# Filler matmuls on TensorE at the attention, feed-forward and tree-sum waits

A Trainium2 kernel in raw Bass, reviewed for correctness before it was run.

## The reference

~~~python
import numpy as np
import jax
import jax.numpy as jnp
def _softmax(x, axis=-1):
    return jax.nn.softmax(x, axis=axis)
def _gelu(x):
    return jax.nn.gelu(x, approximate=True)
def _silu(x):
    return jax.nn.silu(x)
def _sigmoid(x):
    return jax.nn.sigmoid(x)
def _layernorm(x, axis=-1, eps=1e-05):
    m = jnp.mean(x, axis=axis, keepdims=True)
    v = jnp.var(x, axis=axis, keepdims=True)
    return (x - m) / jnp.sqrt(v + eps)
def _scatter_add(tgt, idx, src, axis=0):
    return tgt.at[idx].add(src)
def _segment_sum(src, seg, n):
    return jax.ops.segment_sum(src, seg, n)
kernel_name = 'mk_seq_preln_d2_jaxref_r4_fa5cc8'
def setup_inputs(seed: int=0):
    np.random.seed(seed)
    _w = jnp.asarray
    def _L0_attn_setup():
        import jax, jax.numpy as jnp
        import numpy as np
        HIDDEN = 256
        HEADS = 16
        HEAD_DIM = HIDDEN // HEADS
        BLOCK = 256
        B, S = (1, 1024)
        def _ring_attention(q, k, v, block, scale):
            b, h, s, d = q.shape
            nb = s // block
            kb = jnp.moveaxis(k.reshape(b, h, nb, block, d), 2, 0)
            vb = jnp.moveaxis(v.reshape(b, h, nb, block, d), 2, 0)
            def step(carry, kv):
                num, den = carry
                k_blk, v_blk = kv
                s_blk = jnp.einsum('bhqd,bhkd->bhqk', q, k_blk) * scale
                m = jnp.max(s_blk, axis=-1, keepdims=True)
                e = jnp.exp(s_blk - m)
                num = num + jnp.einsum('bhqk,bhkd->bhqd', e, v_blk)
                den = den + jnp.sum(e, axis=-1, keepdims=True)
                return ((num, den), None)
            init = (jnp.zeros_like(q), jnp.zeros((b, h, s, 1), dtype=q.dtype))
            (num, den), _ = jax.lax.scan(step, init, (kb, vb))
            return num / den
        key = jax.random.key(seed)
        k0, k1, k2, k3, k4 = jax.random.split(key, 5)
        w_scale = 0.02
        return {'hidden_states': jax.random.normal(k0, (B, S, HIDDEN), dtype=jnp.float32), 'w_q': jax.random.normal(k1, (HIDDEN, HIDDEN), dtype=jnp.float32) * w_scale, 'w_k': jax.random.normal(k2, (HIDDEN, HIDDEN), dtype=jnp.float32) * w_scale, 'w_v': jax.random.normal(k3, (HIDDEN, HIDDEN), dtype=jnp.float32) * w_scale, 'w_o': jax.random.normal(k4, (HIDDEN, HIDDEN), dtype=jnp.float32) * w_scale}
    _L0_attn_in = _L0_attn_setup()
    def _L0_ffn_setup():
        import jax, jax.numpy as jnp
        import numpy as np
        def _bitlinear(x, w_latent):
            scale = jax.lax.stop_gradient(jnp.clip(jnp.mean(jnp.abs(w_latent), axis=1, keepdims=True), 1e-05, None))
            tern = jnp.clip(jnp.round(w_latent / scale), -1.0, 1.0)
            w = w_latent + jax.lax.stop_gradient(tern - w_latent)
            return x @ (w * scale).T
        key = jax.random.key(seed)
        ks = jax.random.split(key, 6)
        dim, hidden, rank = (256, 1024, 16)
        B, S = (4, 1024)
        x = jax.random.normal(ks[0], (B, S, dim), dtype=jnp.float32)
        w_fc = 0.02 * jax.random.normal(ks[1], (hidden, dim), dtype=jnp.float32)
        w_proj = 0.02 * jax.random.normal(ks[2], (dim, hidden), dtype=jnp.float32)
        u = 0.02 * jax.random.normal(ks[3], (hidden, rank), dtype=jnp.float32)
        v = 0.02 * jax.random.normal(ks[4], (rank, dim), dtype=jnp.float32)
        fast_b = jax.random.normal(ks[5], (rank, rank), dtype=jnp.float32)
        gate = jnp.float32(0.05)
        return {'x': x, 'fast_b': fast_b, 'w_fc': w_fc, 'w_proj': w_proj, 'u': u, 'v': v, 'gate': gate}
    _L0_ffn_in = _L0_ffn_setup()
    def _L1_attn_setup():
        import jax, jax.numpy as jnp
        import numpy as np
        EMBED = 256
        HEADS = 16
        HEAD_DIM = EMBED // HEADS
        key = jax.random.key(seed)
        k1, k2, k3, k4, k5 = jax.random.split(key, 5)
        scale = 1.0 / np.sqrt(EMBED)
        return {'x': jax.random.normal(k1, (4, 512, EMBED), dtype=jnp.float32), 'qkv_w': jax.random.uniform(k2, (3 * EMBED, EMBED), minval=-scale, maxval=scale, dtype=jnp.float32), 'qkv_b': jax.random.uniform(k3, (3 * EMBED,), minval=-scale, maxval=scale, dtype=jnp.float32), 'out_w': jax.random.uniform(k4, (EMBED, EMBED), minval=-scale, maxval=scale, dtype=jnp.float32), 'out_b': jax.random.uniform(k5, (EMBED,), minval=-scale, maxval=scale, dtype=jnp.float32)}
    _L1_attn_in = _L1_attn_setup()
    def _L1_ffn_setup():
        import jax, jax.numpy as jnp
        import numpy as np
        DIM = 256
        DEPTH = 7
        PAR = 8
        N_NODES = 2 ** (DEPTH + 1) - 1
        WIDTH = PAR * N_NODES
        key = jax.random.key(seed)
        k1, k2, k3, k4 = jax.random.split(key, 4)
        init_k = float(np.sqrt(1.0 / DIM))
        init_k2 = float(np.sqrt(1.0 / ((DEPTH + 1) * PAR)))
        oldx = jax.random.normal(k1, (4, 512, DIM), dtype=jnp.float32)
        W_in = jax.random.uniform(k2, (WIDTH, DIM), jnp.float32, -init_k, init_k)
        b_in = jax.random.uniform(k3, (WIDTH,), jnp.float32, -init_k, init_k)
        W_out = jax.random.uniform(k4, (DIM, WIDTH), jnp.float32, -init_k2, init_k2)
        return {'oldx': oldx, 'W_in': W_in, 'b_in': b_in, 'W_out': W_out}
    _L1_ffn_in = _L1_ffn_setup()
    _d = {'L0_attn_hidden_states': _L0_attn_in['hidden_states'], 'L0_attn_w_q': _L0_attn_in['w_q'], 'L0_attn_w_k': _L0_attn_in['w_k'], 'L0_attn_w_v': _L0_attn_in['w_v'], 'L0_attn_w_o': _L0_attn_in['w_o'], 'L0_ffn_fast_b': _L0_ffn_in['fast_b'], 'L0_ffn_w_fc': _L0_ffn_in['w_fc'], 'L0_ffn_w_proj': _L0_ffn_in['w_proj'], 'L0_ffn_u': _L0_ffn_in['u'], 'L0_ffn_v': _L0_ffn_in['v'], 'L0_ffn_gate': _L0_ffn_in['gate'], 'L1_attn_qkv_w': _L1_attn_in['qkv_w'], 'L1_attn_qkv_b': _L1_attn_in['qkv_b'], 'L1_attn_out_w': _L1_attn_in['out_w'], 'L1_attn_out_b': _L1_attn_in['out_b'], 'L1_ffn_W_in': _L1_ffn_in['W_in'], 'L1_ffn_b_in': _L1_ffn_in['b_in'], 'L1_ffn_W_out': _L1_ffn_in['W_out']}
    _x0 = _d['L0_attn_hidden_states']
    _d['L0_attn_hidden_states'] = jax.random.normal(jax.random.fold_in(jax.random.key(seed), 1), (16, 512, 256), dtype=_x0.dtype)
    del _x0
    return _d
def reference(L0_attn_hidden_states, L0_attn_w_q, L0_attn_w_k, L0_attn_w_v, L0_attn_w_o, L0_ffn_fast_b, L0_ffn_w_fc, L0_ffn_w_proj, L0_ffn_u, L0_ffn_v, L0_ffn_gate, L1_attn_qkv_w, L1_attn_qkv_b, L1_attn_out_w, L1_attn_out_b, L1_ffn_W_in, L1_ffn_b_in, L1_ffn_W_out):
    def _L0_attn_ref(hidden_states, w_q, w_k, w_v, w_o):
        import jax, jax.numpy as jnp
        import numpy as np
        HIDDEN = 256
        HEADS = 16
        HEAD_DIM = HIDDEN // HEADS
        BLOCK = 256
        B, S = (1, 1024)
        def _ring_attention(q, k, v, block, scale):
            b, h, s, d = q.shape
            nb = s // block
            kb = jnp.moveaxis(k.reshape(b, h, nb, block, d), 2, 0)
            vb = jnp.moveaxis(v.reshape(b, h, nb, block, d), 2, 0)
            def step(carry, kv):
                num, den = carry
                k_blk, v_blk = kv
                s_blk = jnp.einsum('bhqd,bhkd->bhqk', q, k_blk) * scale
                m = jnp.max(s_blk, axis=-1, keepdims=True)
                e = jnp.exp(s_blk - m)
                num = num + jnp.einsum('bhqk,bhkd->bhqd', e, v_blk)
                den = den + jnp.sum(e, axis=-1, keepdims=True)
                return ((num, den), None)
            init = (jnp.zeros_like(q), jnp.zeros((b, h, s, 1), dtype=q.dtype))
            (num, den), _ = jax.lax.scan(step, init, (kb, vb))
            return num / den
        b, s, _ = hidden_states.shape
        q = (hidden_states @ w_q).reshape(b, s, HEADS, HEAD_DIM).transpose(0, 2, 1, 3)
        k = (hidden_states @ w_k).reshape(b, s, HEADS, HEAD_DIM).transpose(0, 2, 1, 3)
        v = (hidden_states @ w_v).reshape(b, s, HEADS, HEAD_DIM).transpose(0, 2, 1, 3)
        scale = HEAD_DIM ** (-0.5)
        out = _ring_attention(q, k, v, BLOCK, scale)
        out = out.transpose(0, 2, 1, 3).reshape(b, s, HIDDEN)
        return out @ w_o
    def _L0_ffn_ref(x, fast_b, w_fc, w_proj, u, v, gate):
        import jax, jax.numpy as jnp
        import numpy as np
        def _bitlinear(x, w_latent):
            scale = jax.lax.stop_gradient(jnp.clip(jnp.mean(jnp.abs(w_latent), axis=1, keepdims=True), 1e-05, None))
            tern = jnp.clip(jnp.round(w_latent / scale), -1.0, 1.0)
            w = w_latent + jax.lax.stop_gradient(tern - w_latent)
            return x @ (w * scale).T
        h = _bitlinear(x, w_fc) + gate * (x @ v.T @ fast_b.T @ u.T)
        r = jnp.maximum(h, 0.0)
        return _bitlinear(r * r, w_proj)
    def _L1_attn_ref(x, qkv_w, qkv_b, out_w, out_b):
        import jax, jax.numpy as jnp
        import numpy as np
        EMBED = 256
        HEADS = 16
        HEAD_DIM = EMBED // HEADS
        b, n, _ = x.shape
        qkv = (jnp.einsum('bne,fe->bnf', x, qkv_w) + qkv_b).reshape(b, n, 3, HEADS, HEAD_DIM)
        q, k, v = (qkv[:, :, 0], qkv[:, :, 1], qkv[:, :, 2])
        scores = jnp.einsum('bnhd,bmhd->bhnm', q, k) / jnp.sqrt(jnp.float32(HEAD_DIM))
        attn = jax.nn.softmax(scores, axis=-1)
        out = jnp.einsum('bhnm,bmhd->bnhd', attn, v).reshape(b, n, EMBED)
        return jnp.einsum('bne,fe->bnf', out, out_w) + out_b
    def _L1_ffn_ref(oldx, W_in, b_in, W_out):
        import jax, jax.numpy as jnp
        import numpy as np
        DIM = 256
        DEPTH = 7
        PAR = 8
        N_NODES = 2 ** (DEPTH + 1) - 1
        WIDTH = PAR * N_NODES
        x = oldx.reshape(-1, DIM)
        B = x.shape[0]
        logits = x @ W_in.T + b_in
        decisions = (logits > 0).astype(jnp.int32).reshape(B, PAR, N_NODES)
        acts = jax.nn.silu(logits).reshape(B, PAR, N_NODES)
        current = jnp.zeros((B, PAR), dtype=jnp.int32)
        dmap = jax.nn.one_hot(current, N_NODES, dtype=acts.dtype)
        for d in range(DEPTH):
            cur_platform = 2 ** d - 1
            next_platform = 2 ** (d + 1) - 1
            moves = jnp.take_along_axis(decisions, current[..., None], axis=2)[..., 0]
            current = (current - cur_platform) * 2 + moves + next_platform
            dmap = dmap + jax.nn.one_hot(current, N_NODES, dtype=acts.dtype)
        masked = acts * jax.lax.stop_gradient(dmap)
        out = masked.reshape(B, WIDTH) @ W_out.T
        return out.reshape(oldx.shape)
    x = L0_attn_hidden_states
    x = x + _L0_attn_ref(_layernorm(x, axis=-1), L0_attn_w_q, L0_attn_w_k, L0_attn_w_v, L0_attn_w_o)
    x = x + _L0_ffn_ref(_layernorm(x, axis=-1), L0_ffn_fast_b, L0_ffn_w_fc, L0_ffn_w_proj, L0_ffn_u, L0_ffn_v, L0_ffn_gate)
    x = x + _L1_attn_ref(_layernorm(x, axis=-1), L1_attn_qkv_w, L1_attn_qkv_b, L1_attn_out_w, L1_attn_out_b)
    x = x + _L1_ffn_ref(_layernorm(x, axis=-1), L1_ffn_W_in, L1_ffn_b_in, L1_ffn_W_out)
    return x
_drawn_inputs = setup_inputs
def setup_inputs(seed=0):
    import zlib
    import numpy as np
    out = dict(_drawn_inputs(seed))
    spreads = {}
    factors = {'L0_attn_w_q': 8.0,
     'L0_attn_w_k': 8.0,
     'L0_attn_w_v': 3.416,
     'L0_attn_w_o': 3.425,
     'L0_ffn_fast_b': 8.0,
     'L0_ffn_u': 8.0,
     'L0_ffn_v': 8.0,
     'L1_attn_qkv_b': 8.0,
     'L1_attn_out_b': 8.0,
     'L1_ffn_b_in': 6.837}
    for name, (base, spread) in spreads.items():
        noise = np.random.default_rng([zlib.crc32(name.encode()), seed]).standard_normal(out[name].shape)
        drawn = base * np.exp(spread * noise) if base else spread * noise
        out[name] = jnp.asarray(drawn.astype(out[name].dtype))
    for name, factor in factors.items():
        out[name] = (out[name] * factor).astype(out[name].dtype)
    return out
~~~

## The kernel before

This version passed the check below.

Parts that the change does not touch are left out, as marked.

~~~python
import concourse.bass as bass
from concourse import mybir
from contextlib import ExitStack
import numpy as np
F32 = mybir.dt.float32
F16 = mybir.dt.float16
ACT = mybir.ActivationFunctionType
ALU = mybir.AluOpType
AX = mybir.AxisListType
P = 128
B, S, D = 16, 512, 256
T = S // P
KD = D // P
H = 16
HD = D // H
HH = P // HD
G = 4
NG = H // G
QSCALE = HD ** -0.5
BLK = 256
F0 = 1024
M0 = F0 // P
PAR, DEPTH = 8, 7
NODES = 2 ** (DEPTH + 1) - 1
INNER = 2 ** DEPTH - 1
LEAVES = NODES - INNER
EPS = 1e-5
RANK = 16
HI, LO = 0, 1
QPART = [HI, HI, LO]
KPART = [HI, LO, HI]
SLOTS = len(QPART)
WS = 64.0
HALF = 64
MROW = SLOTS * HD
NMR = 3 * (S // BLK)
KROWS = MROW + NMR
PAIR = 2
PAIRS = B // PAIR
PHASES = 8
ATT = {0: 0, 1: 1, 4: 2, 5: 3}
NATT = len(ATT)
UNITS = PAIR * M0
TREES = PAIR * PAR
LEAD = 7
ROWS = G * NMR
def build(nc, t, out):
    ctx = ExitStack()
    with ctx:
        def sb(name, shape, dt=F32):
            return ctx.enter_context(nc.sbuf_tensor(name, shape, dt))
        def sem(name):
            return ctx.enter_context(nc.semaphore(name))
# ... lines 54 to 59 left out
        wo = [sb(f"wo{l}", [P, 2, KD, D], F16) for l in range(2)]
        wfc = sb("wfc", [P, 2, KD, F0], F16)
        wpt = sb("wpt", [P, M0, D], F16)
        sclb = sb("sclb", [P, 2, D])
# ... lines 64 to 72 left out
        idf = sb("idf", [P, P])
        idb = sb("idb", [P, P], F16)
        gate = sb("gate", [P, 1])
        qst = sb("qst", [P, PAIR, H // 2, S], F16)
# ... lines 77 to 120 left out
        ps = ctx.enter_context(nc.psum_tensor("ps", [P, 8, S], F32))
# ... lines 122 to 186 left out
        loads = [
            (raw_fc, t["wfcT"].rearrange("(k p) n -> p k n", p=P)),
            (raw_pr, t["wprT"].rearrange("(k p) n -> p k n", p=P)),
            (fbs, t["fast_b"]), (uTs, t["uT"]), (vs, t["v"]), (gate[:], t["gate"]),
            (idf[:], t["idf"]), (idb[:], t["idb"].bitcast(F16)),
            *((raw_attn[:, i], w.rearrange("(k p) n -> p k n", p=P)) for i, w in enumerate(
                (t["wq0"], t["wk0"], t["wv0"], t["wo0"], t["wqkvT"][:, 0:D], t["wqkvT"][:, D:2 * D], t["wqkvT"][:, 2 * D:3 * D], t["wo1T"]))),
# ... lines 194 to 200 left out
        ALL_IN = 16 * (len(loads) - PAIR)
        w_parts = [(raw_attn[:, 4 * l + i], w[l][:, HI], w[l][:, LO]) for l in range(2) for i, w in enumerate((wq, wk, wv, wo))]
        w_parts += [
            (raw_in, *(win[:, p].rearrange("p k a n -> p k (a n)") for p in (HI, LO))),
            (raw_out[0:INNER, :, 0, :], wout[0:INNER, HI, :, 0, :], wout[0:INNER, LO, :, 0, :]),
            (raw_out[0:LEAVES, :, 1, :], wout[0:LEAVES, HI, :, 1, :], wout[0:LEAVES, LO, :, 1, :]),
            (raw_fc, wfc[:, HI], wfc[:, LO]),
        ]
        TERN = 18
        NORM = {0: 0, 1: 1, 2: 2, 4: 3, 3: 4, 5: 5, 6: 6, 7: 7}
        DONE = {0: 0, 2: 1, 1: 2, 3: 3, 4: 4, 5: 5, 6: 6, 7: 7}
        T_BANK = {0: (7, 6), 1: (6, 7), 2: (1, 7), 3: (6, 7), 4: (0, 1), 5: (6, 7), 6: (1, 7), 7: (7, 6)}
        Q_BANK = {0: (6, 7, 6, 7), 1: (7, 7, 7, 7), 4: (0, 1, 6, 7), 5: (7, 7, 7, 7)}
        V_BANK = {0: (6, 7), 1: (7, 7), 4: (0, 1), 5: (7, 7)}
        N_BANK = {0: (7, 7, 7, 7), 1: (7, 0, 1, 7), 4: (7, 7, 7, 7), 5: (7, 6, 7, 6)}
        A_BANK = {0: (7, 0), 1: (0, 1), 4: (7, 0), 5: (7, 6)}
        P_BANK = {0: (1, 0), 1: (7, 6), 4: (1, 0), 5: (7, 6)}
        FFN = {2: 0, 3: 1, 6: 2, 7: 3}
        NFFN = len(FFN)
        def group_at(ph, g):
            return NG if ph % 2 and g == 0 else g
        def nat_h(ph):
            return h2 if ph == 1 else h[:]
        row_bank = bank[7].bitcast(F16)[0:ROWS]
        def sel_at(a, leaf):
            return bank[leaf if a < TREES - 4 else 6 + leaf]
        @block.sync
        def _(sp):
# ... lines 229 to 240 left out
            def stack_up(n, ai, c):
                hf, (dst, slots) = c // 2, ((qst, QPART), (kst, KPART))[c % 2]
                for part in (HI, LO):
                    sp.wait_ge((qk_hi, qk_lo)[part], n * 4 + (c + 1))
                    for s in range(SLOTS):
# ... lines 246 to 267 left out
            for b in range(PAIRS):
                more = b + 1 < PAIRS
                for ai in range(NATT):
                    n = b * NATT + ai
                    if ai % 2 == 0:
# ... lines 273 to 279 left out
                        rows_up(n + 1, ai + 1, 0)
                    else:
                        for g in range(1, NG):
                            rows_up(n, ai, g)
# ... lines 284 to 307 left out
        def _(pool):
# ... lines 309 to 315 left out
            def qk_low(n, c):
                pool.wait_ge(qk_sb, n * 4 + (c + 1))
                nc.gpsimd.tensor_tensor(parts[:, LO, c, :], qk[:, c % 2, :], parts[:, HI, c, :], ALU.subtract).then_inc(qk_lo, 1)
            def split_maxima(n, l, g):
                u, k = g % 2, n * (4 * NG) + 4 * g
                pool.wait_ge(max_rd, n * (H * T) + (g + 1) * (G * T))
                a = nmax[:, u] if l == 0 else nmax[:, u, :, 0:1, :].to_broadcast([P, T * 2, 2, 2])
                nc.gpsimd.tensor_tensor(np_[:, u, :, 0], a, zero[:].to_broadcast([P, T * 2, 2, 2]), ALU.add).then_inc(msplit, 1)
                pool.wait_ge(msplit, k + 1)
# ... lines 325 to 418 left out
        def _(act):
# ... lines 420 to 429 left out
            def hT_high(b, ph, k):
                act.wait_ge(hT_ps, (b * PHASES + NORM[ph]) * KD + (k + 1))
                nc.scalar.activation(hT[ph % 2][:, HI, k, :], bank[T_BANK[ph][k]], ACT.Copy).then_inc(hT_hi, 1)
            def qk_read(n, ph, c):
                l = ph // 4
                act.wait_ge(qk_ps, n * 4 + (c + 1))
                scale = (1.0 if c % 2 else QSCALE) / WS
                bias = bqk[:, c:c + 1] if l else 0.0
                src = bank[Q_BANK[ph][c]]
                nc.scalar.activation(parts[:, HI, c, :], src, ACT.Identity, scale=scale, bias=bias).then_inc(qk_hi, 1)
                if c >= 2:
                    act.wait_ge(qk_lo, n * 4 + (c - 1))
# ... lines 442 to 454 left out
            def attn_high(n, ph, k):
                act.wait_ge(aT_ps, n * KD + (k + 1))
                nc.scalar.activation(hT[ph % 2][:, HI, k, :], bank[A_BANK[ph][k]], ACT.Copy).then_inc(aT_hi, 1)
            def exps(b, ph, s, hf):
                n, g = b * NATT + ATT[ph], s // G
# ... lines 460 to 465 left out
            def attention_even(b, ph):
                n, nxt = b * NATT + ATT[ph], ph + 1
                for s in range(H):
# ... lines 469 to 472 left out
                    if s % G == 1:
                        row_read(*((n, (s + 3) // G) if s < 13 else (n + 1, 0)))
                    if s in (1, 2):
                        hT_high(b, nxt, s - 1)
# ... lines 477 to 515 left out
            for b in range(PAIRS):
# ... lines 517 to 552 left out
                for a in range(TREES):
                    for leaf, rows in ((1, LEAVES), (0, INNER)):
                        if leaf:
                            act.wait_ge(lg_ps, b * (2 * TREES) + (2 * a + 2))
                            if a >= 2:
                                act.wait_ge(masked_sb, b * (2 * TREES) + 2 * (a - 1))
                        else:
                            act.wait_ge(dec_sb, b * TREES + (a + 1))
                        nc.scalar.activation(actv[0:rows, a % 2, leaf, :], bank[2 + leaf][0:rows], ACT.Silu, scale=1.0 / WS,
# ... lines 562 to 588 left out
        def _(dve):
# ... lines 590 to 658 left out
            def hT_low(b, ph, k):
                dve.wait_ge(hT_hi, (b * PHASES + NORM[ph]) * KD + (k + 1))
                nc.vector.tensor_tensor(hT[ph % 2][:, LO, k, :], bank[T_BANK[ph][k]], hT[ph % 2][:, HI, k, :], ALU.subtract).then_inc(hT_lo, 1)
            def values(n, ph, j):
                dve.wait_ge(v_ps, n * 2 + (j + 1))
# ... lines 664 to 667 left out
            def maxima(n, l, e, tts):
                u, half, slot = e // G % 2, e % 2, e % G // 2
                for tt in tts:
                    dve.wait_ge(max_ps, n * (H * T) + (T * e + tt + 1))
                    if l == 0:
                        nc.vector.tensor_reduce(nmax[:, u, 2 * tt + half, :, slot], bank[tt % 2].rearrange("p (a s) -> p a s", s=BLK),
                                                AX.X, ALU.max, negate=True).then_inc(max_rd, 1)
                    else:
                        nc.vector.tensor_reduce(nmax[:, u, 2 * tt + half, 0, slot:slot + 1], bank[tt % 2],
                                                AX.X, ALU.max, negate=True).then_inc(max_rd, 1)
            def natural(n, ph, tt):
                nat = bank[N_BANK[ph][tt]].rearrange("p (a c) -> p a c", c=2 * HD)
# ... lines 680 to 685 left out
            def attn_low(n, ph, k):
                dve.wait_ge(aT_hi, n * KD + (k + 1))
                nc.vector.tensor_tensor(hT[ph % 2][:, LO, k, :], bank[A_BANK[ph][k]], hT[ph % 2][:, HI, k, :], ALU.subtract).then_inc(aT_lo, 1)
            def attn_residual(b, ph, half):
                q = ph % 2
# ... lines 691 to 713 left out
            def attention_even(b, ph):
                n, l, nxt = b * NATT + ATT[ph], ph // 4, ph + 1
                for s in range(H):
                    ahead = (n, l, s + LEAD) if s + LEAD < H else (n + 1, l, s + LEAD - H)
                    maxima(*ahead, (0, 1))
                    if s == 0 and l:
# ... lines 720 to 866 left out
        def _(pe):
            mm = nc.tensor.matmul
            pe.wait_ge(w_in, ALL_IN)
            pe.wait_ge(ones_set, 4)
            pe.wait_ge(abs_done, 1)
            for j in range(2):
                for k in range(KD):
                    i = mm(bank[j], onesf, wabs[:, k * F0 + j * S:k * F0 + (j + 1) * S], start=k == 0, stop=k == KD - 1)
                i.then_inc(mean_ps, 1)
            pe.wait_ge(abs_done, 2)
            for k in range(M0):
                i = mm(bank[2][:, 0:D], onesp, wabs[:, k * D:(k + 1) * D], start=k == 0, stop=k == M0 - 1)
            i.then_inc(mean_ps, 1)
            for j in range(2):
                mm(bank[4 + j][0:RANK], fbs, uTs[:, j * S:(j + 1) * S], start=True, stop=True).then_inc(g1_ps, 1)
            pe.wait_ge(g1_sb, 1)
            pe.wait_ge(tern, 1)
            for k in range(KD):
                for j in range(2):
                    mm(bank[[0, 6][k] + j], vs[:, k * P:(k + 1) * P], g1[:, j * S:(j + 1) * S],
                       start=True, stop=True).then_inc(low_ps, 1)
            pe.wait_ge(w_lo, len(w_parts))
            pe.wait_ge(krows_in, 32)
            PRODUCTS = ((HI, HI), (LO, HI), (HI, LO))
            def by_weight(out_ps, w, col, width, src, arrive=None):
                for k in range(KD):
                    if arrive:
                        arrive(k)
                    for i, (a, c) in enumerate(PRODUCTS):
                        ins = mm(out_ps, w[:, a, k, col:col + width], src[:, c, k, :], start=k + i == 0, stop=k == KD - 1 and i == 2)
                return ins
            def by_token(out_ps, w, tt, src):
                for k in range(KD):
                    for i, (a, c) in enumerate(PRODUCTS):
                        ins = mm(out_ps, src[:, c, k, tt * P:(tt + 1) * P], w[:, a, k, :], start=k + i == 0, stop=k == KD - 1 and i == 2)
                return ins
            def transposed(b, ph, k):
# ... lines 904 to 909 left out
                pe.wait_ge(hT_hi, (b * PHASES + NORM[ph]) * KD + (k + 1))
                pe.wait_ge(hT_lo, (b * PHASES + NORM[ph]) * KD + (k + 1))
            def qk_unit(n, ph, c, part=None):
                l, out_ps = ph // 4, bank[Q_BANK[ph][c]]
                for k in range(KD):
                    if part in (None, k):
                        for i, (a, d) in enumerate(PRODUCTS):
                            ins = mm(out_ps, (wq, wk)[c % 2][l][:, a, k, c // 2 * P:c // 2 * P + P], hT[ph % 2][:, d, k, :],
                                     start=k + i == 0, stop=k == KD - 1 and i == 2)
                if part in (None, KD - 1):
                    ins.then_inc(qk_ps, 1)
            def v_unit(n, ph, j, part=None):
                l = ph // 4
                for i in range(2):
                    if part in (None, i):
                        ins = by_token(bank[V_BANK[ph][j]][:, i * D:(i + 1) * D], wv[l], 2 * j + i, hT[ph % 2])
                if part in (None, 1):
                    ins.then_inc(v_ps, 1)
            def maxima(n, ai, e, tt, first=True):
                v = T * e + tt
                if first and e % (2 * G) == 0 and tt == 0:
                    pe.wait_ge(stack[e // (2 * G)], n * (16 * 4 * SLOTS) + 16 * 4 * SLOTS)
                if first or v >= 2:
                    pe.wait_ge(max_rd, n * (H * T) + (v - 1))
                lo, hi = e % 2 * HALF, e % 2 * HALF + MROW
                mm(bank[tt % 2], qst[lo:hi, ai % 2, e // 2, tt * P:(tt + 1) * P], kst[lo:hi, ai % 2, e // 2, :],
                   start=True, stop=True).then_inc(max_ps, 1)
            def maxima_rows(n, g):
                pe.wait_ge(msplit, n * (4 * NG) + 4 * (g + 1))
                for tt in range(T):
                    i = nc.tensor.transpose(row_bank[:, tt * P:(tt + 1) * P], npart[:, g % 2, tt, :], idb[:])
                i.then_inc(mrow_ps, 1)
            def scores(n, ai, s, kt):
                lo, hi = s % 2 * HALF, s % 2 * HALF + KROWS
                i = mm(bank[2 + kt], kst[lo:hi, ai % 2, s // 2, kt * P:(kt + 1) * P], qst[lo:hi, ai % 2, s // 2, :], start=True, stop=True)
                if kt % 2:
                    i.then_inc(exp_ps, 1)
            def weighted(n, ai, g, kt):
                if kt == 0 and not (ai == 0 and g == 0):
                    pe.wait_ge(oT_sb, n * NG + g)
                if kt == 0 and g == 0:
                    pe.wait_ge(v_sb, n * 2 + 2)
                pe.wait_ge(exp_rd, n * (2 * H) + (2 * (G * g + G - 1) + kt // 2 + 1))
                for j in range(G):
                    i = mm(bank[6][32 * j:32 * j + 32], vn[:, ai % 2, kt, G * g + j, :], probs[:, g % 2, kt, j, :],
                           start=kt == 0, stop=kt == T - 1)
                i.then_inc(pv_step, 1)
            def natural(n, ph, tt):
                for g in range(NG):
                    i = nc.tensor.transpose(bank[N_BANK[ph][tt]][:, g * P:(g + 1) * P], oT[:, group_at(ph, g), tt * P:(tt + 1) * P], idf[:])
                i.then_inc(nat_ps, 1)
            def attn_T(n, ph, k):
                for tt in range(T):
                    i = nc.tensor.transpose(bank[A_BANK[ph][k]][:, tt * P:(tt + 1) * P], nat_h(ph)[:, tt, k * P:(k + 1) * P], idf[:])
                i.then_inc(aT_ps, 1)
            def projected(n, ph, half):
                for i in range(2):
                    ins = by_token(bank[P_BANK[ph][half]][:, i * D:(i + 1) * D], wo[ph // 4], 2 * half + i, hT[ph % 2])
                ins.then_inc(proj_ps, 1)
            def pair_of_tiles(b, ph, n, ahead, s, hf):
                for kt in (2 * hf, 2 * hf + 1):
                    if ahead:
                        maxima(*ahead, kt)
                    if kt % 2 == 0:
                        if s == 0:
                            if ph % 2:
                                pe.wait_ge(exp_rd, n * (2 * H) + (hf - 1))
                            if ph == 4 and hf:
                                pe.wait_ge(scl_mul, b * (2 * PAIR) + 2 * PAIR)
                        else:
                            pe.wait_ge(exp_rd, n * (2 * H) + (2 * s + hf - 1))
                    scores(n, ATT[ph], s, kt)
            def attention_even(b, ph):
                ai, nxt = ATT[ph], ph + 1
                n = b * NATT + ai
                for s in range(H):
                    ahead = (n, ai, s + LEAD) if s + LEAD < H else (n + 1, ai + 1, s + LEAD - H)
                    if s % G == 0:
                        g = s // G
                        pe.wait_ge(mstack[g % 2], n * (2 * 32) + 32 * (g // 2 + 1))
                    pair_of_tiles(b, ph, n, ahead, s, 0)
                    if s >= G:
                        weighted(n, ai, s // G - 1, s % G)
                    pair_of_tiles(b, ph, n, ahead, s, 1)
                    if s == 1:
                        maxima_rows(n, 1)
                        transposed(b, nxt, 0)
                    if s == 2:
                        pe.wait_ge(mrow_sb, n * NG + 2)
                        transposed(b, nxt, 1)
                    if s == 3:
                        hT_read(b, nxt, 0)
                        hT_read(b, nxt, 1)
                        qk_unit(n + 1, nxt, 0)
                    if s == 4:
                        pe.wait_ge(qk_sb, (n + 1) * 4 + 1)
                        qk_unit(n + 1, nxt, 1)
                    if s == 5:
                        pe.wait_ge(qk_sb, (n + 1) * 4 + 2)
                        maxima_rows(n, 2)
                    if s == 6:
                        pe.wait_ge(mrow_sb, n * NG + 3)
                        v_unit(n + 1, nxt, 0, 0)
                    if s == 7:
                        v_unit(n + 1, nxt, 0, 1)
                    if s == 8:
                        pe.wait_ge(v_sb, (n + 1) * 2 + 1)
                        v_unit(n + 1, nxt, 1)
                    if s == 9:
                        pe.wait_ge(v_sb, (n + 1) * 2 + 2)
                        maxima_rows(n, 3)
                    if s == 10:
                        pe.wait_ge(mrow_sb, n * NG + 4)
                        qk_unit(n + 1, nxt, 2, 0)
                    if s == 11:
                        qk_unit(n + 1, nxt, 2, 1)
                    if s == 12:
                        pe.wait_ge(qk_sb, (n + 1) * 4 + 3)
                        qk_unit(n + 1, nxt, 3)
                    if s == 13:
                        pe.wait_ge(qk_sb, (n + 1) * 4 + 4)
                        maxima_rows(n + 1, 0)
            def attention_odd(b, ph):
                ai, nxt = ATT[ph], ph + 1
                n = b * NATT + ai
                for s in range(H):
                    ahead = (n, ai, s + LEAD) if s + LEAD < H else None
                    if s % G == 0:
                        g = s // G
                        pe.wait_ge(mstack[g % 2], n * (2 * 32) + 32 * (g // 2 + 1))
                    pair_of_tiles(b, ph, n, ahead, s, 0)
                    if s < G:
                        weighted(n - 1, ai - 1, NG - 1, s)
                    else:
                        weighted(n, ai, s // G - 1, s % G)
                    pair_of_tiles(b, ph, n, ahead, s, 1)
                    if s == 1:
                        maxima_rows(n, 1)
                    if s == 3:
                        pe.wait_ge(mrow_sb, n * NG + 2)
                        pe.wait_ge(oT_sb, n * NG)
                        natural(n - 1, ph - 1, 0)
                    if s == 4:
                        pe.wait_ge(attn_sb, (n - 1) * T + 1)
# ... lines 1054 to 1081 left out
            def hidden(b, c):
# ... lines 1083 to 1085 left out
                if c % M0 == 0:
                    def arrive(k):
                        hT_read(b, 2 + c // M0, k)
                by_weight(bank[2 + c % 2], wfc, c % M0 * P, P, hT[c // M0], arrive).then_inc(fc_ps, 1)
            def project(b, c):
                k = c % M0
                pe.wait_ge(sq_lo, b * UNITS + (c + 1))
                for tt in range(T):
                    for part in (rhi, rlo):
                        i = mm(bank[4 + tt // 2][:, tt % 2 * D:(tt % 2 + 1) * D], part[:, k, tt * P:(tt + 1) * P], wpt[:, k, :],
                               start=k == 0 and tt % 2 == 0 and part is rhi, stop=k == M0 - 1 and part is rlo, skip_group_check=True)
                    if k == M0 - 1 and tt % 2:
                        i.then_inc(acc_ps, 1)
# ... lines 1099 to 1107 left out
            def select(b, a):
# ... lines 1109 to 1111 left out
                for leaf, rows in ((0, INNER), (1, LEAVES)):
                    mm(sel_at(a, leaf)[0:rows], anc[:, leaf * INNER:leaf * INNER + rows], dec[0:INNER, a % 2, :],
                       start=True, stop=True).then_inc(sel_ps, 1)
            def tree_sum(b, a):
                c = a % PAR
                for leaf, rows in ((0, INNER), (1, LEAVES)):
                    pe.wait_ge(mlo_sb, b * (2 * TREES) + (2 * a + leaf + 1))
                    for tt in range(T):
                        for j, (part, w) in enumerate(((mhi, HI), (mhi, LO), (mlo, HI))):
                            i = mm(bank[4 + tt // 2][:, tt % 2 * D:(tt % 2 + 1) * D], part[0:rows, a % 2, leaf, tt * P:(tt + 1) * P],
                                   wout[0:rows, w, c, leaf, :], start=c == 0 and leaf == 0 and j == 0 and tt % 2 == 0,
                                   stop=c == PAR - 1 and leaf == 1 and j == 2, skip_group_check=True)
                        if c == PAR - 1 and leaf == 1 and tt % 2:
                            i.then_inc(acc_ps, 1)
            transposed(0, 0, 0)
            transposed(0, 0, 1)
            hT_read(0, 0, 0)
            hT_read(0, 0, 1)
            qk_unit(0, 0, 0)
            qk_unit(0, 0, 1)
            pe.wait_ge(qk_sb, 1)
            v_unit(0, 0, 0)
            pe.wait_ge(qk_sb, 2)
            v_unit(0, 0, 1)
            pe.wait_ge(v_sb, 1)
            qk_unit(0, 0, 2)
            pe.wait_ge(v_sb, 2)
            qk_unit(0, 0, 3)
            pe.wait_ge(stack[0], 16 * 4 * SLOTS)
            for e in range(LEAD):
                for tt in range(T):
                    maxima(0, 0, e, tt, False)
                if e == 4:
                    pe.wait_ge(qk_sb, 4)
                    maxima_rows(0, 0)
            for b in range(PAIRS):
                more = b + 1 < PAIRS
                attention_even(b, 0)
                attention_odd(b, 1)
                n1, n2 = b * NATT + 1, b * NATT + 2
                weighted(n1, 1, NG - 1, 0)
                hidden(b, 0)
                weighted(n1, 1, NG - 1, 1)
                hidden(b, 1)
                weighted(n1, 1, NG - 1, 2)
                hidden(b, 2)
                weighted(n1, 1, NG - 1, 3)
                project(b, 0)
                hidden(b, 3)
                project(b, 1)
                pe.wait_ge(oT_sb, n1 * NG + NG)
                natural(n1, 1, 0)
                natural(n1, 1, 1)
                natural(n1, 1, 2)
                hidden(b, 4)
                project(b, 2)
                pe.wait_ge(attn_sb, n1 * T + 1)
                natural(n1, 1, 3)
                for c in range(5, M0):
                    hidden(b, c)
                    project(b, c - 2)
                project(b, 6)
                project(b, 7)
                pe.wait_ge(attn_sb, n1 * T + T)
                attn_T(n1, 1, 0)
                attn_T(n1, 1, 1)
                pe.wait_ge(aT_hi, n1 * KD + KD)
                pe.wait_ge(aT_lo, n1 * KD + KD)
                projected(n1, 1, 0)
                projected(n1, 1, 1)
                transposed(b, 4, 0)
                transposed(b, 4, 1)
                hT_read(b, 4, 0)
                hT_read(b, 4, 1)
                qk_unit(n2, 4, 0)
                qk_unit(n2, 4, 1)
                transposed(b, 3, 0)
                transposed(b, 3, 1)
                pe.wait_ge(qk_sb, n2 * 4 + 1)
                v_unit(n2, 4, 0)
                pe.wait_ge(qk_sb, n2 * 4 + 2)
                v_unit(n2, 4, 1)
                hT_read(b, 3, 0)
                qk_unit(n2, 4, 2)
                hT_read(b, 3, 1)
                qk_unit(n2, 4, 3)
                hidden(b, 8)
                hidden(b, 9)
                hidden(b, 10)
                project(b, 8)
                lead = [(e, tt) for e in range(LEAD) for tt in (0, 2)]
                def lead_tiles(n, ai, i):
                    e, tt = lead[i]
                    maxima(n, ai, e, tt)
                    maxima(n, ai, e, tt + 1)
                pe.wait_ge(v_sb, n2 * 2 + 2)
                lead_tiles(n2, 2, 0)
                hidden(b, 11)
                lead_tiles(n2, 2, 1)
                project(b, 9)
                lead_tiles(n2, 2, 2)
                hidden(b, 12)
                lead_tiles(n2, 2, 3)
                project(b, 10)
                lead_tiles(n2, 2, 4)
                hidden(b, 13)
                lead_tiles(n2, 2, 5)
                project(b, 11)
                lead_tiles(n2, 2, 6)
                hidden(b, 14)
                lead_tiles(n2, 2, 7)
                project(b, 12)
                lead_tiles(n2, 2, 8)
                hidden(b, 15)
                lead_tiles(n2, 2, 9)
                project(b, 13)
                lead_tiles(n2, 2, 10)
                project(b, 14)
                lead_tiles(n2, 2, 11)
                project(b, 15)
                pe.wait_ge(qk_sb, n2 * 4 + 4)
                maxima_rows(n2, 0)
                lead_tiles(n2, 2, 12)
                lead_tiles(n2, 2, 13)
                attention_even(b, 4)
                attention_odd(b, 5)
                n3, n4 = b * NATT + 3, (b + 1) * NATT
                weighted(n3, 3, NG - 1, 0)
                for a in range(TREES):
                    logits(b, a)
                    if a == 0:
                        weighted(n3, 3, NG - 1, 1)
                    if a == 1:
                        weighted(n3, 3, NG - 1, 2)
                        weighted(n3, 3, NG - 1, 3)
                    if a == 2:
                        pe.wait_ge(oT_sb, n3 * NG + NG)
                        natural(n3, 5, 0)
                        natural(n3, 5, 1)
                    if a == 3:
                        pe.wait_ge(attn_sb, n3 * T + T)
                        attn_T(n3, 5, 0)
                        attn_T(n3, 5, 1)
                    if a == 4:
                        pe.wait_ge(aT_hi, n3 * KD + KD)
                        pe.wait_ge(aT_lo, n3 * KD + KD)
                        projected(n3, 5, 0)
                    if a == 6:
                        transposed(b, 7, 0)
                        transposed(b, 7, 1)
                    if more and a == 8:
                        transposed(b + 1, 0, 0)
                        transposed(b + 1, 0, 1)
                    if more and a == 9:
                        hT_read(b + 1, 0, 0)
                        hT_read(b + 1, 0, 1)
                        qk_unit(n4, 0, 0)
                    if more and a == 10:
                        pe.wait_ge(qk_sb, n4 * 4 + 1)
                        v_unit(n4, 0, 0)
                    if more and a == 11:
                        pe.wait_ge(v_sb, n4 * 2 + 1)
                        qk_unit(n4, 0, 2)
                    if more and a >= 13:
                        lead_tiles(n4, 0, 2 + 3 * (a - 13))
                    if a == PAR + 2:
                        pe.wait_ge(x_upd, (b * PHASES + 6) * 2 + 2)
                    if a >= 2:
                        tree_sum(b, a - 2)
                    if a == 2:
                        pe.wait_ge(attn_sb, n3 * T + 1)
                        natural(n3, 5, 2)
                        pe.wait_ge(attn_sb, n3 * T + 2)
                        natural(n3, 5, 3)
                    if a == 4:
                        projected(n3, 5, 1)
                    if more and a == 9:
                        qk_unit(n4, 0, 1)
                    if more and a == 10:
                        pe.wait_ge(qk_sb, n4 * 4 + 2)
                        v_unit(n4, 0, 1)
                    if more and a == 11:
                        pe.wait_ge(v_sb, n4 * 2 + 2)
                        qk_unit(n4, 0, 3)
                    if more and a == 12:
                        pe.wait_ge(masked_sb, b * (2 * TREES) + 2 * a)
                        pe.wait_ge(qk_sb, n4 * 4 + 4)
                    if more and a >= 12:
                        lead_tiles(n4, 0, 0 if a == 12 else 3 + 3 * (a - 13))
                    select(b, a)
                    if more and a >= 12:
                        lead_tiles(n4, 0, 1 + 3 * (a - 12))
                tree_sum(b, TREES - 2)
                if more:
                    lead_tiles(n4, 0, 11)
                pe.wait_ge(masked_sb, b * (2 * TREES) + 2 * TREES)
                if more:
                    maxima_rows(n4, 0)
                tree_sum(b, TREES - 1)
                if more:
                    lead_tiles(n4, 0, 12)
                    lead_tiles(n4, 0, 13)
                pe.wait_ge(x_upd, (b + 1) * (2 * PHASES))
def bits(c):
    return c.astype(np.float16).view(np.uint16)
def constants():
    anc = np.zeros((INNER, NODES), np.float32)
    right = np.zeros(NODES, np.float32)
    for node in range(NODES):
        c = node
        while c:
            parent = (c - 1) // 2
            turn = c - 2 * parent - 1
            anc[parent, node] = 1.0 if turn else -1.0
            right[node] += turn
            c = parent
    thr = np.zeros((P, 2), np.float32)
    thr[:INNER, 0] = right[:INNER]
    thr[:LEAVES, 1] = right[INNER:]
    krows = np.zeros((NMR, H, S), np.float32)
    for r in range(NMR):
        blk = r % (S // BLK)
        krows[r, :, blk * BLK:(blk + 1) * BLK] = 1.0
    return {"anc": bits(anc), "thr": thr, "krows": bits(krows.reshape(NMR, H * S)),
            "idf": np.eye(P, dtype=np.float32), "idb": bits(np.eye(P, dtype=np.float32))}
def by_feature(w):
    return w.reshape(-1, H // HH, HH // 2, 2, HD).transpose(0, 1, 3, 4, 2).reshape(-1, D)
def kernel(**inp):
    import concourse.bacc as _bacc
    from concourse.bass_utils import run_bass_kernel_spmd as _run
    a = {k: np.asarray(v) for k, v in inp.items()}
    qkv_b = a["L1_attn_qkv_b"]
    qkv_w = a["L1_attn_qkv_w"]
    b_in = a["L1_ffn_b_in"].reshape(PAR, NODES)
    bias_in = np.zeros((P, PAR, 2), b_in.dtype)
    bias_in[:INNER, :, 0] = b_in[:, :INNER].T
    bias_in[:LEAVES, :, 1] = b_in[:, INNER:].T
    data = {
        "x": a["L0_attn_hidden_states"],
        "wq0": by_feature(a["L0_attn_w_q"]), "wk0": by_feature(a["L0_attn_w_k"]), "wv0": a["L0_attn_w_v"], "wo0": a["L0_attn_w_o"],
        "wfcT": a["L0_ffn_w_fc"].T, "wprT": a["L0_ffn_w_proj"].T,
        "fast_b": a["L0_ffn_fast_b"], "uT": a["L0_ffn_u"].T, "v": a["L0_ffn_v"],
        "gate": np.broadcast_to(a["L0_ffn_gate"].reshape(1, 1), (P, 1)),
        "wqkvT": np.concatenate([by_feature(qkv_w[:D].T), by_feature(qkv_w[D:2 * D].T), qkv_w[2 * D:].T], 1), "wo1T": a["L1_attn_out_w"].T,
        "bqk": by_feature(qkv_b[:2 * D].reshape(2, D)).reshape(2, 2, P).transpose(2, 1, 0).reshape(P, 4),
        "bv": np.broadcast_to(qkv_b[2 * D:], (P, D)),
        "bo": np.broadcast_to(a["L1_attn_out_b"], (P, D)),
        "winT": a["L1_ffn_W_in"].T, "woutT": a["L1_ffn_W_out"].T,
        "bin": bias_in.reshape(P, PAR * 2),
    }
    data.update(constants())
    nc = _bacc.Bacc("TRN2", target_bir_lowering=False, num_devices=1, dynamic_dma_scratch_size=1024)
    arrays, t = {}, {}
    for name, v in data.items():
        arrays[f"in_{name}"] = np.ascontiguousarray(v)
        t[name] = nc.dram_tensor(f"in_{name}", v.shape, mybir.dt.from_np(v.dtype), kind="ExternalInput").ap()
    out = nc.dram_tensor("out_0", (B, S, D), F32, kind="ExternalOutput").ap()
    build(nc, t, out)
    r = _run(nc, [arrays], core_ids=[0])
    return r.results[0]["out_0"]
~~~

## The change

TensorE drops to its slow clock when it idles, and this kernel has stretches where it waits on softmax maxima, transposes, projections or layer norms. The change adds `keep_going(k, free)`, which issues `k` discarded 128x128x512 fp16 matmuls from resident operands (`idb`, `wfc`) into a spare PSUM bank. The calls go at those stretches: the first heads of `attention_even`, the hand-over between the two FFN halves, the lead-in to phase 4, and the end of the tree sum. Bank 6 is used before `weighted` needs it, and bank 2 is used where `hidden` or `scores` will start it again.

~~~diff
--- before.py
+++ after.py
@@ -965,8 +965,11 @@
             def projected(n, ph, half):
                 for i in range(2):
                     ins = by_token(bank[P_BANK[ph][half]][:, i * D:(i + 1) * D], wo[ph // 4], 2 * half + i, hT[ph % 2])
                 ins.then_inc(proj_ps, 1)
+            def keep_going(k, free):
+                for _ in range(k):
+                    mm(free, idb[:], wfc[:, HI, 0, 0:S], start=True, stop=True)
             def pair_of_tiles(b, ph, n, ahead, s, hf):
                 for kt in (2 * hf, 2 * hf + 1):
                     if ahead:
                         maxima(*ahead, kt)
@@ -989,9 +992,13 @@
                         pe.wait_ge(mstack[g % 2], n * (2 * 32) + 32 * (g // 2 + 1))
                     pair_of_tiles(b, ph, n, ahead, s, 0)
                     if s >= G:
                         weighted(n, ai, s // G - 1, s % G)
+                    else:
+                        keep_going(2, bank[6])
                     pair_of_tiles(b, ph, n, ahead, s, 1)
+                    if s == 0:
+                        keep_going(2, bank[6])
                     if s == 1:
                         maxima_rows(n, 1)
                         transposed(b, nxt, 0)
                     if s == 2:
@@ -1169,19 +1176,23 @@
                 natural(n1, 1, 3)
                 for c in range(5, M0):
                     hidden(b, c)
                     project(b, c - 2)
+                keep_going(2, bank[2])
                 project(b, 6)
                 project(b, 7)
                 pe.wait_ge(attn_sb, n1 * T + T)
                 attn_T(n1, 1, 0)
                 attn_T(n1, 1, 1)
+                keep_going(5, bank[2])
                 pe.wait_ge(aT_hi, n1 * KD + KD)
                 pe.wait_ge(aT_lo, n1 * KD + KD)
                 projected(n1, 1, 0)
                 projected(n1, 1, 1)
+                keep_going(7, bank[2])
                 transposed(b, 4, 0)
                 transposed(b, 4, 1)
+                keep_going(6, bank[2])
                 hT_read(b, 4, 0)
                 hT_read(b, 4, 1)
                 qk_unit(n2, 4, 0)
                 qk_unit(n2, 4, 1)
@@ -1227,13 +1238,17 @@
                 project(b, 13)
                 lead_tiles(n2, 2, 10)
                 project(b, 14)
                 lead_tiles(n2, 2, 11)
+                keep_going(3, bank[2])
                 project(b, 15)
                 pe.wait_ge(qk_sb, n2 * 4 + 4)
                 maxima_rows(n2, 0)
+                keep_going(3, bank[2])
                 lead_tiles(n2, 2, 12)
+                keep_going(4, bank[2])
                 lead_tiles(n2, 2, 13)
+                keep_going(4, bank[2])
                 attention_even(b, 4)
                 attention_odd(b, 5)
                 n3, n4 = b * NATT + 3, (b + 1) * NATT
                 weighted(n3, 3, NG - 1, 0)
@@ -1308,10 +1323,13 @@
                 if more:
                     maxima_rows(n4, 0)
                 tree_sum(b, TREES - 1)
                 if more:
+                    keep_going(2, bank[6])
                     lead_tiles(n4, 0, 12)
+                    keep_going(4, bank[6])
                     lead_tiles(n4, 0, 13)
+                    keep_going(2, bank[6])
                 pe.wait_ge(x_upd, (b + 1) * (2 * PHASES))
 def bits(c):
     return c.astype(np.float16).view(np.uint16)
 def constants():
~~~

## The check

The check is the build for the chip, then a run in the instruction-level simulator with its race detector on. The run must end, and the outputs must be finite and agree with the reference within bounds. The ways it can end:

A. it passes
B. a data race: two accesses to the same memory (SBUF, PSUM or DRAM) that nothing orders, a PSUM bank conflict among them
C. a semaphore race: a wait that different increments can meet, or an increment or clear that is not ordered with a wait and can change what the wait sees
D. deadlock or hang: instructions wait on each other for ever, whether the build finds the cycle, the simulator stops, or the run times out
E. NaN or inf turns up in an output or on the way
F. wrong values: finite, but they differ from the reference by more than the check allows
G. a read of memory that was never written or still holds another tile's data, or an access out of bounds
H. the build refuses the kernel: no space, an operand or instruction that the hardware rules do not allow, or a check of the builder such as low-precision accumulation
I. the chip stops the program with an error

## The review, before the run

`keep_going` has no wait and no increment. It overwrites all 128 partitions and 512 columns of `free` (`start=True`). Each call is therefore safe only if earlier PE waits already prove that every reader of that bank has finished.

**Operands.** `idb[:]` is [128,128] fp16 and `wfc[:, HI, 0, 0:S]` is [128,512] fp16. The output is one fp32 bank. Both operands are ready before the main loop (`pe.wait_ge(w_in, ALL_IN)`, `pe.wait_ge(w_lo, len(w_parts))`). Shapes, dtypes and initialisation are fine.

**Semaphores.** No count changes and no wait is added, so no new deadlock or semaphore race appears.

**Bank 6 in `attention_even`, s = 0 and 1.** The last earlier user is `qk_unit(..., 2)`, since `Q_BANK[0][2]` and `Q_BANK[4][2]` are both 6. PE passes `qk_sb >= n*4+4` before entering phase 0 (both for the first pair and at a == 12) and phase 4. These calls are safe.

**Bank 6 in `attention_even`, s = 2.** This place deserves the least trust.
- At the end of s = 1, PE runs `transposed(b, nxt, 0)`. `nxt` is 1 or 5, and `T_BANK[1]` and `T_BANK[5]` are both `(6, 7)`, so that output is in bank 6.
- ACT reads it in `hT_high` and DVE reads it in `hT_low`, both through `bank[T_BANK[ph][k]]`.
- PE confirms those reads only at `hT_read(b, nxt, 0)`, after the second pair of s = 3.
- The new `else: keep_going(2, bank[6])` also runs at s = 2 and s = 3, before that confirmation.

The waits PE passes between the transpose and the s = 2 filler are these:
- `exp_rd >= n*32 + 2*2 + 0 - 1 = n*32+3`. This proves only the first half of head 1's exponentials. ACT issues `hT_high(b, nxt, 0)` in its own s = 1 trip, after `row_read`.
- `max_rd >= n*64 + 35` and then `+36`, for v = 36 and 37. This proves DVE finished head 8's maxima, which is its s = 1 trip.

Neither wait names `hT_hi` or `hT_lo`. They would cover the reads only if DVE placed `hT_low` ahead of its last s = 1 maxima, or if ACT placed `hT_high` ahead of head 1's first exponential and DVE were covered too. Those lines are not shown. Either order would stall the maxima or exponential stream behind the transpose, so it is unlikely.

Otherwise PE writes bank 6 while ACT and DVE may still have to read it. That is an unordered write against a read. The Trainium skill's PSUM page adds that a TensorE write meeting another engine's read in the same bank and quadrant is a collision. If the filler lands first, `hT` holds `wfc` values instead of the normalised input.

By s = 3, `exp_rd >= n*32+5` and `max_rd >= n*64+40` probably do cover both reads.

**Bank 2 after the `range(5, M0)` loop.** This is the second doubtful place. `hidden(b, 6)` used `bank[2 + 6 % 2]`, which is bank 2. The last wait before the filler is `project(b, 5)`, with `sq_lo >= b*16+6`, covering units 0 to 5. Unit 6 is confirmed only in `project(b, 6)`, which comes after the filler. It is ordered only if the hidden ACT code reads unit 6 before finishing unit 5, or if `hidden(b, 7)` waits further than double buffering needs.

**Other bank 2 calls.** The calls with 5, 7 and 6 matmuls follow `project(b, 7)`, so units 6 and 7 are consumed. The call before `project(b, 15)` follows `project(b, 14)`, whose wait covers unit 14, the last user of bank 2. The later ones precede `scores`, which restarts bank 2 in PE order. These are safe.

**Bank 6 at the tail.** `select` uses bank 6 for a >= 12, and `masked_sb >= b*32+32` is waited before these calls. They are safe.

**Numerics.** Filler results are never read where the ordering holds. `weighted` and the other real users start with `start=True`.

Chances: A 7%, B 84%, C 1%, D 1%, E 1%, F 4%, G 1%, H 0.5%, I 0.5%.

Forecast: B

## The result

The version failed with a data race.

~~~text
PsumBankConflict: PSUM bank conflict (core 0): Activation READ(ps) and the earlier PE WRITE(ps) both use PSUM bank 6, partitions 0-31, and nothing orders them: the earlier instruction is PE instruction #142 and engine Activation is only synchronized with PE instructions through #136. Two engines may not access one 2048-byte PSUM bank within the same 32-partition quadrant at the same time, reads included and whether or not their bytes overlap (here partitions 0-127 on PE and 0-127 on Activation): the bank is one single-ported RAM per partition and the hardware does not arbitrate. On trn2 the NEFF runs to completion and NRT reports TRAINIUM_NC_ERROR_TYPE_PSUM_COLLISION (NRT_EXEC_COMPLETED_WITH_ERR, code 1004), a colliding read can return corrupted data and a colliding Activation or DVE write is mostly dropped; measured for every pairing of a PE write, an Activation read or write and a DVE read or write in one block, clean across quadrants and across banks. Order the two with a semaphore wait, or put them on different banks. (neuron-cc's scheduler fences such pairs, in a pass concourse does not run; Tile serializes the accesses to each PSUM bank.)
Prior Instruction I-17754 :  PE Matmult out=[dt.float32@ps_set+3072:[[4096, 128], [1, 512]]] in=[dt.float16@wfc_set:[[4096, 128], [1, 512]], dt.float16@idb_set:[[128, 128], [1, 128]]] start_tensor_calc=True stop_tensor_calc=True tile_size=(128, 128) tile_position=(0, 0) 
Current Instruction I-4061 : ACT Activation wait:S[hT_ps]>=3 out=[dt.float16@hT1_set:[[2048, 128], [1, 512]]] in=[dt.float32@ps_set+3072:[[4096, 128], [1, 512]], 0, 1, 0] func=ActivationFunctionType.Copy  update:S[hT_hi]++1
~~~

## The repair

A later version passed the same check. Against the failing version:

~~~diff
--- before.py
+++ after.py
@@ -987,20 +987,20 @@
                 n = b * NATT + ai
                 for s in range(H):
                     ahead = (n, ai, s + LEAD) if s + LEAD < H else (n + 1, ai + 1, s + LEAD - H)
                     if s % G == 0:
                         g = s // G
                         pe.wait_ge(mstack[g % 2], n * (2 * 32) + 32 * (g // 2 + 1))
                     pair_of_tiles(b, ph, n, ahead, s, 0)
                     if s >= G:
                         weighted(n, ai, s // G - 1, s % G)
-                    else:
-                        keep_going(2, bank[6])
+                    elif s < 2:
+                        keep_going(3, bank[6])
                     pair_of_tiles(b, ph, n, ahead, s, 1)
                     if s == 0:
                         keep_going(2, bank[6])
                     if s == 1:
                         maxima_rows(n, 1)
                         transposed(b, nxt, 0)
                     if s == 2:
                         pe.wait_ge(mrow_sb, n * NG + 2)
                         transposed(b, nxt, 1)
~~~

## Why

**The fault.** The added branch `else: keep_going(2, bank[6])` in `attention_even` runs for every s below G = 4. At s = 1, after that trip's filler, PE issues `transposed(b, nxt, 0)`. For phases 0 and 4 the next phase is 1 or 5, and `T_BANK` is `(6, 7)` for both. The transposed input therefore lands in bank 6.

ACT reads it in `hT_high` and DVE reads it in `hT_low`. The first PE wait shown for those reads is in `hT_read(b, nxt, 0)`, after the second pair of tiles at s = 3. The filler at s = 2 comes before that wait and overwrites the whole bank.

**The message, counted out.** `ps_set+3072` with 512 columns per bank is bank 6, and the inputs `wfc_set` and `idb_set` identify `keep_going`. The reader waits for `S[hT_ps]>=3`. That is (0·8 + `NORM[1]`)·2 + 1, so it is `hT_high` of pair 0, phase 1, k = 0.

PE's matmuls and transposes can be counted from the start, with one `transposed` taken as four transposes because its body is left out:

- Weight preparation is 4 + 8 + 2 + 4 = 18.
- `transposed(0, 0, 0)` and `transposed(0, 0, 1)` bring it to 26, the four q/k units to 50, and the two v units to 74.
- The 28 lead maxima bring it to 102, and `maxima_rows(0, 0)` to 106.
- s = 0 adds 4 + 2 + 4 + 2, giving 118. s = 1 adds 4 + 2 + 4, giving 128.
- `maxima_rows(n, 1)` gives 132, and `transposed(b, nxt, 0)` gives 136.
- At s = 2 the first pair of tiles adds 4, giving 140. The two fillers are #141 and #142.

So #136 is the last transpose that this value of `hT_ps` announces, and #142 is the second filler of the s = 2 trip. Both numbers match the message.

Between those points PE waits only for `max_rd` 35 and 36 and `exp_rd` 3. The run shows that these did not hold PE back until ACT had read bank 6. DVE's `hT_low` waits for `hT_hi`, so its read comes later still. The check stopped before reaching it.

**The repair.** `elif s < 2:` removes the fillers at s = 2 and s = 3. At s = 0 and 1 they run before `transposed(b, nxt, 0)` in PE's own order, and ACT's wait on `hT_ps` follows that transpose. PE's next write to bank 6 is `weighted` at s = 4, after `hT_read` at s = 3 has waited for `hT_hi` and `hT_lo`.

This cures the fault, because nothing now overwrites the transposed input before it is read. Making ACT wait for the filler would give an order, but the wrong one, since the input would already be gone (not run).

The change from `keep_going(2, bank[6])` to `keep_going(3, bank[6])` has nothing to do with the fault. All other `keep_going` calls stand unchanged in the version that passed.

**Not settled.** The repair drops s = 2 and s = 3 together, so no run shows whether the s = 3 filler alone would race. By then PE has waited for `exp_rd` 5 and `max_rd` 40. Whether those cover `hT_low` depends on lines left out.

## On a chip

It could do harm: the message says that on trn2 two such accesses at the same time end with code 1004 and that the read can return corrupted data, and the Trainium skill's PSUM page reports the same for a TensorE write meeting another engine's read in one bank and quadrant. By the code, a filler that finishes first leaves a copy of `wfc` values in bank 6 where the transposed input was, so `hT` would be wrong even without an overlap in time. No chip run of this kernel is shown.

## The review in hindsight

The review was right about the letter, the trip and the pair of accesses. The deciding step was to follow bank 6 through `T_BANK[1]` and `T_BANK[5]`, then to list what PE waits for between the transpose and the s = 2 filler: "Neither wait names `hT_hi` or `hT_lo`." It also said which left-out orderings could still save the code, and the run showed that none does.

One supporting statement is incomplete. "The last earlier user is `qk_unit(..., 2)`" holds for phase 4 and for the first pair in phase 0. For later pairs in phase 0 `sel_at` sends `select` to bank 6 from a = 12 on, after `qk_unit(n4, 0, 2)` at a = 11. What appears to close that case is the wait for `masked_sb` after the trees, which the review quotes only under the tail; the lines that increment it are left out. The conclusion stands, since the repaired version keeps fillers at s = 0 and 1 and passed.

The second doubt, the bank 2 call before `project(b, 6)`, was left open. The repaired version keeps that call and passed.

## What to carry to other kernels

A matmul whose result is thrown away is still a real write to its PSUM bank. When filler work is added, look up in every bank table, and in every bank index written in the code, who else uses that bank, and follow each real result from its first write, accumulation included, to the PE wait that proves its readers are done. No filler may fall between those two points. Check each trip that a branch covers separately: here the same call was safe at s = 0 and 1 and raced at s = 2.
